# A change to a kernel

A Trainium2 kernel in raw Bass. Each change is traced through the code before it is run; then its result is given, and at the end why.

## The inputs

The reference program's inputs, by name, type and shape:

~~~text
x: float32 [4, 2048, 512]
ctx_1024: float32 [4, 77, 512]
mask_BxS2_bf0: bool [4, 77]
mask_BxS2_bk1: bool [4, 77]
g_xattn: float32 [2]
g_ffn: float32 [2]
L0_xattn_conv_w: float32 [4, 512, 512]
L0_xattn_conv_b: float32 [512]
L0_ffn_weight: float32 [512, 512]
L0_ffn_bias: float32 [512]
L1_xattn_U_w: float32 [512, 512]
L1_xattn_D_param: float32 [1, 512]
L1_ffn_Wr: float32 [512, 8]
L1_ffn_W1: float32 [8, 512, 2048]
L1_ffn_W2: float32 [8, 2048, 512]
~~~

## The kernel

This version passes the check below. Parts that the changes do not touch are left out, as marked.

~~~python
import math
from contextlib import ExitStack
import concourse.bass as bass
from concourse import mybir
F32 = mybir.dt.float32
F32R = mybir.dt.float32r
BF16 = mybir.dt.bfloat16
FP8 = mybir.dt.float8e4
I32 = mybir.dt.int32
U8 = mybir.dt.uint8
ALU = mybir.AluOpType
ACT = mybir.ActivationFunctionType
# ... lines 13 to 15 left out
def ds(start, size):
    return bass.ds(start, size)
def flamingo_two_layers(nc, x, ctx, kmask, g_xattn, g_ffn, conv_w, conv_b, ffn_w, ffn_b, u_w, d_param,
                        wr, w1, w2, out):
    B, S, D = x.shape
    L = ctx.shape[1]
# ... lines 22 to 25 left out
    G = T * P
    NG = B * S // G
    NQ = S // G
# ... lines 29 to 36 left out
    CT = CAP // P
    NC = E * CT
    CH = 2
# ... lines 40 to 44 left out
    CI = MAXC + 8
# ... lines 46 to 48 left out
    RING = 8
# ... lines 50 to 55 left out
    slot_d = nc.dram_tensor("slot_d", [P * NC, 2], F32, kind="Internal").ap()
# ... lines 57 to 59 left out
    with top:
# ... lines 61 to 70 left out
        bank = [top.enter_context(nc.psum_tensor(f"bank{i}", [P, 512], F32)) for i in range(8)]
        tables = sb("tables", [1, 2 * CI + 3 * (E + 1)], I32)
        chunk_col, unit_col = tables[0:1, 0:CI], tables[0:1, CI:2 * CI]
# ... lines 74 to 80 left out
        def tb(name, shape, dt):
            size = math.prod(shape[1:]) * {F32: 4, F32R: 4, I32: 4, BF16: 2, FP8: 1}[dt]
# ... lines 83 to 113 left out
        ohs, rpe, pos, posm, over, fl1, fl2 = (small("ohs", E), small("rpe", T, E), small("pos", T), small("posm", T, dt=I32),
                                               small("over", T), small("fl1", T), small("fl2", T))
        flat, posi = small("flat", T, dt=I32), small("posi", T, dt=I32)
        pay = small("pay", T, 2)
        inputs_end = 2 * KB * CN * 4
        tb("smalls_room", [P, inputs_end // 4 + 2 * NC - smalls_size[0] // 4], F32)
        assert smalls_size[0] == inputs_end + 2 * NC * 4
        with nc.sbuf_tensor("stage", [P, RING, 2, D], F32) as stage:
# ... lines 122 to 126 left out
        xdT_hi = tb("xdT_hi", [P, KB, G], F32R)
        xdT_lo = tb("xdT_lo", [P, KB, G], F32R)
# ... lines 129 to 137 left out
        a_n1, a_bh, a_sq, a_ch, a_uh, a_st, a_al, a_th, a_tt, a_sd, a_re, a_mc, a_md, a_lt = (
            sem("a_" + n) for n in ("n1", "bh", "sq", "ch", "uh", "st", "al", "th", "tt", "sd", "re", "mc", "md", "lt"))
        p_bt, p_bm, p_ct, p_cu, p_cs, p_cr, p_ca, p_co, p_la, p_lb, p_dp, p_lt = (
            sem("p_" + n) for n in ("bt", "bm", "ct", "cu", "cs", "cr", "ca", "co", "la", "lb", "dp", "lt"))
# ... lines 142 to 144 left out
        v_sm, v_scf, v_tl, v_x3, v_ys, v_la, v_re = (sem("v_" + n) for n in ("sm", "scf", "tl", "x3", "ys", "la", "re"))
        v_r, v_oh, v_pp, v_fl, v_pay, v_tok, v_flat = (sem("v_" + n) for n in ("r", "oh", "pp", "fl", "pay", "tok", "flat"))
        LN = 2 * T + 1
# ... lines 148 to 152 left out
        b_s, b_sm = bank[4], bank[7]
# ... lines 154 to 159 left out
        def wait(eng, s, value):
            if isinstance(value, int) and value <= 0:
                assert value == 0
                return
            eng.wait_ge(s, value)
        STAGES = 6
        STEPS = NG + STAGES - 1
        def final(g):
            return isinstance(g, int) and g == NG - 1
        def groups(t):
            if not isinstance(t, int):
# ... lines 171 to 180 left out
        with setup:
# ... lines 182 to 205 left out
            slot0 = st("slot0", [P, NC, 2], F32)
# ... lines 207 to 243 left out
            bank_of = {f"{name}{n}": at for name, banks in
                       (("xcT", (1, 2, 1, 2)), ("wd", (1, 2, 6, 0)), ("uw", (3, 4, 5, 7)), ("cxT", (6, 0, 3)), ("uq", (4, 5, 6, 0)))
                       for n, at in enumerate(banks)}
# ... lines 247 to 255 left out
        x2T_hi = tb("x2T_hi", [P, KB, G], F32R)
        x2T_lo = tb("x2T_lo", [P, KB, G], F32R)
        up_hi = tb("up_hi", [P, KB, G], F32R)
        up_lo = tb("up_lo", [P, KB, G], F32R)
# ... lines 260 to 268 left out
        sT = tb("sT", [L, G], F32)
        al = tb("al", [P, T, L], F32)
        alT_hi = tb("alT_hi", [L, G], F32R)
        alT_lo = tb("alT_lo", [L, G], F32R)
        lT = tb("lT", [2 * E, G], F32)
        zrow = lT[0:1, :]
        lq = small("lq", T, 4, E)
        e_w = [sem(f"e_w{i}") for i in range(RING)]
        e_split = [sem(f"e_split{i}") for i in range(RING)]
        w1v = w1.rearrange("e (k p) f -> (e k) p f", p=P)
        w2v = w2.rearrange("e f d -> (e f) d")
        def load_weight_block(sp, e, f):
            s = f % RING
# ... lines 282 to 287 left out
        def scratch(n):
            at = taken[0]
            taken[0] = at + n
            assert taken[0] <= 1536 - P
            return plan[:, at:at + n]
# ... lines 293 to 297 left out
        before = scratch((E + 1) * E)
# ... lines 299 to 309 left out
        with exp:
# ... lines 311 to 313 left out
            slots = eb("slots", [P, NC, 2], F32)
            eb("stage_room", [P, RING, 2, D], F32)
# ... lines 316 to 335 left out
            idx_t = eb("idx_t", [P, CH], I32)
            idx_x = eb("idx_x", [P, CH], I32)
            gates_of = eb("gates_of", [P, CH + 1], F32)
            gp, gpu = gates_of[:, 0:CH], gates_of[:, CH:CH + 1]
            idx_u = eb("idx_u", [P, 2], I32)
            idx_tu, idx_xu = idx_u[:, 0:1], idx_u[:, 1:2]
            e_slots, e_gt, e_gx, e_sc = sem("e_slots"), sem("e_gt"), sem("e_gx"), sem("e_sc")
# ... lines 343 to 348 left out
            u_gt, u_gx, u_sc, u_ix, u_it = (sem("u_" + n) for n in ("gt", "gx", "sc", "ix", "it"))
# ... lines 350 to 358 left out
            def w1_block(f):
                return stage[:, f % RING, 0, :].rearrange("p (k c) -> p k c", k=KB)
            def w2_block(f):
                return stage[:, f % RING, 1, :]
            def load(eng, ap, top_value, least=0):
                return nc.values_load(ap, engines=[eng.engine], min_val=least, max_val=top_value)
            def expert_units(eng, e):
                begin = load(eng, unit_first[:, ds(e, 1)], MAXU)
                end = load(eng, unit_first[:, ds(e + 1, 1)], MAXU, 1)
                return begin, end
            def expert_chunks(eng, e):
                begin = load(eng, chunk_first[:, ds(e, 1)], MAXC)
                last = load(eng, chunk_last[:, ds(e, 1)], MAXC)
                return begin, last
            def experts_on_sync(sp):
                def load_weights(e, done=0, end=FB):
                    for f in range(done, end):
                        s = f % RING
                        wait(sp, e_split[s], e * (2 * FB // RING) + 2 * (f // RING))
# ... lines 378 to 380 left out
                sp.dma_start(slots[:, :, :].rearrange("p c w -> p (c w)"),
                             slot_d.rearrange("(p c) w -> p (c w)", p=P)).then_inc(e_slots, 16)
                load_weights(0, RING)
                with sp.Fori(1, E) as e:
                    load_weights(e)
            def experts_on_gpsimd(pool, last_y):
                def fetch(dst, table, idx, s):
                    pool.indirect_dma_start(out=dst, out_offset=None, in_=table,
                                            in_offset=bass.IndirectOffsetOnAxis(ap=idx, axis=0),
                                            bounds_check=N, oob_is_err=False).then_inc(s, 16)
                def put(src, idx, s):
                    pool.indirect_dma_start(out=of, out_offset=bass.IndirectOffsetOnAxis(ap=idx, axis=0),
                                            in_=src, in_offset=None, bounds_check=N - 1,
                                            oob_is_err=False).then_inc(s, 16)
                def split_w1(e):
                    for f in range(FB):
                        pool.wait_ge(e_h1, e * FB + f + 1)
                        settled(pool)
                        fs = slice(f * P, f * P + P)
                        pool.tensor_tensor(w1_lo[:, :, fs], w1_block(f), w1_hi[:, :, fs].bitcast(F32),
                                           ALU.subtract).then_inc(e_split[f % RING], 1)
                def chunk_inputs(c):
                    at = load(pool, chunk_col[:, ds(c, 1)], NC - CH)
                    pool.tensor_copy(idx_t[:, :], slots[:, ds(at, CH), 0].bitcast(I32)).then_inc(e_it, 1)
                    pool.wait_ge(e_it, c + 1)
# ... lines 406 to 415 stand in the diff
                def unit(u):
                    pool.wait_ge(u_T, u + 1)
                    settled(pool)
                    unit_inputs(u + 1)
                    pool.wait_ge(u_out, u + 1)
                    settled(pool)
                    put(obu[:, :], idx_xu[:, 0:1], u_sc)
                    pool.wait_ge(u_sc, (u + 1) * 16)
                    settled(pool)
                    at = load(pool, unit_col[:, ds(u, 1)], NC - 1)
                    pool.tensor_copy(idx_xu[:, :], slots[:, ds(at, 1), 0].bitcast(I32)).then_inc(u_ix, 1)
                    pool.tensor_copy(gpu[:, :], slots[:, ds(at, 1), 1]).then_inc(u_ix, 1)
                    pool.wait_ge(u_ix, (u + 1) * 2)
                    settled(pool)
                    fetch(xgu[:, :], x3_d, idx_xu[:, 0:1], u_gx)
                def chunk(c):
                    pool.wait_ge(e_T, c + 1)
                    settled(pool)
                    chunk_inputs(c + 1)
                    pool.wait_ge(e_out, (c + 1) * CH)
                    settled(pool)
                    for i in range(CH):
                        put(ob[:, i, :], idx_x[:, i:i + 1], e_sc)
                    pool.wait_ge(e_sc, (c + 1) * (16 * CH))
                    settled(pool)
                    at = load(pool, chunk_col[:, ds(c, 1)], NC - CH)
                    pool.tensor_copy(idx_x[:, :], slots[:, ds(at, CH), 0].bitcast(I32)).then_inc(e_ix, 1)
                    pool.tensor_copy(gp[:, :], slots[:, ds(at, CH), 1]).then_inc(e_ix, 1)
                    pool.wait_ge(e_ix, (c + 1) * 2)
                    settled(pool)
                    for i in range(CH):
                        fetch(xg[:, i, :], x3_d, idx_x[:, i:i + 1], e_gx)
                pool.memset(idx_x[:, :], N).then_inc(e_ini, 1)
# ... lines 449 to 458 stand in the diff
                pool.wait_ge(s_x3, 16 * NG)
                pool.wait_ge(s_y, 16 * NG)
                pool.memset(ob[:, :, :], 0.0).then_inc(e_ini, 1)
                pool.wait_ge(e_ini, 4)
                with pool.Fori(0, E - 1) as e:
                    begin, end = expert_units(pool, e)
                    with pool.Fori(begin, end) as u:
                        unit(u)
                    first_c, last_c = expert_chunks(pool, e)
                    with pool.Fori(first_c, last_c) as c:
                        chunk(c)
                    chunk(last_c)
                    split_w1(e + 1)
                begin, end = expert_units(pool, E - 1)
                with pool.Fori(begin, end) as u:
                    unit(u)
                first_c, all_c = expert_chunks(pool, E - 1)
                with pool.Fori(first_c, all_c) as c:
                    chunk(c)
                pool.wait_ge(u_out, end + 1)
                settled(pool)
# ... lines 480 to 490 left out
            def experts_on_scalar(act):
                def chunk_inputs(c):
                    act.wait_ge(e_T, c + 1)
                    if not isinstance(c, int):
                        act.wait_ge(e_m1, c * FB)
                    for i in range(CH):
                        act.activation(inT_hi[:, :, i * P:i * P + P], tbk[i][:, :].rearrange("p (k c) -> p k c", k=KB),
                                       ACT.Copy).then_inc(e_ih, 1)
                def unit_inputs(u):
                    act.wait_ge(u_T, u + 1)
                    act.activation(uT_hi[:, :, :], unit_tb[:, :].rearrange("p (k c) -> p k c", k=KB),
                                   ACT.Copy).then_inc(u_ih, 1)
                def first_high(which, f):
                    s = f % RING
                    act.wait_ge(e_w[s], 32 * (f // RING + 1))
                    if which == 1:
                        act.wait_ge(p_cu, KB * NG)
                        act.activation(w1_hi[:, :, f * P:f * P + P], w1_block(f), ACT.Copy).then_inc(e_h1, 1)
                    else:
                        act.wait_ge(v_x3, T * (NG - T + f // T + 1))
                        act.activation(w2_hi[:, f, :], w2_block(f), ACT.Copy).then_inc(e_h2, 1)
                def split_high(e, f, last):
                    s = f % RING
                    act.wait_ge(e_w[s], e * (32 * (FB // RING)) + 32 * (f // RING + 1))
                    act.wait_ge(e_m2, last * FB + f + 1)
                    act.activation(w1_hi[:, :, f * P:f * P + P], w1_block(f), ACT.Copy).then_inc(e_h1, 1)
                    act.activation(w2_hi[:, f, :], w2_block(f), ACT.Copy).then_inc(e_h2, 1)
                def opening_chunk(u):
                    act.wait_ge(o_T, u + 1)
                    for i in range(CH):
                        act.activation(inT_hi[:, :, i * P:i * P + P], acc[i][:, :].rearrange("p (k c) -> p k c", k=KB),
                                       ACT.Copy).then_inc(o_ih, 1)
                def unit(u, opening=False):
# ... lines 524 to 527 left out
                    def turned(q):
                        act.wait_ge(u_tr, u * NF + NF + q + 1)
                        act.wait_ge(u_m2, u * NF + NF + q - 1)
                        act.activation(huT_hi[:, q % 2, :, :], turned_bank[q % 2][:, :].rearrange("p (f c) -> p f c", f=FQ),
                                       ACT.Copy).then_inc(u_hh, 1)
# ... lines 533 to 539 left out
                    unit_inputs(u + 1)
# ... lines 541 to 543 left out
                def chunk(c, following=None):
                    for f in range(FB):
                        act.wait_ge(e_m1, c * FB + f + 1)
                        act.activation(part[:, f % 2, :], hb[f % 4][:, CN:2 * CN], ACT.Copy).then_inc(e_part, 1)
# ... lines 548 to 557 left out
                def experts():
                    act.sem_inc(u_h, NF)
                    for f in range(RING + 2, RING + 4):
# ... lines 561 to 564 left out
                    unit_inputs(0)
                    act.wait_ge(g_y, T * NG)
                    act.dma_start(of[ds((NG - 1) * G, G), :].rearrange("(j p) e -> p j e", p=P),
                                  y[:, :, :]).then_inc(s_y, 16)
                    for f in range(RING + 4, FB):
# ... lines 570 to 596 left out
            def experts_on_tensor(pe):
# ... lines 598 to 608 left out
                def weights(e, f):
                    pe.wait_ge(e_split[f % RING], e * (2 * FB // RING) + 2 * (f // RING + 1))
                def unit(e, u, c):
                    def hidden(q):
# ... lines 613 to 615 left out
                        qs = slice(q * FQ * P, q * FQ * P + FQ * P)
# ... lines 617 to 662 left out
                def first_product(f):
                    fs = slice(f * P, f * P + P)
# ... lines 665 to 672 left out
                def second_product(f):
                    for i in range(CH):
                        js = slice(i * P, i * P + P)
# ... lines 676 to 679 left out
                def chunk(e, c, end, following=None):
                    begin_next = end_next = first_next = last_next = None
                    for f in range(FB + BEHIND):
                        if following is not None:
                            if f == 3:
                                begin_next = load(pe, unit_first[:, ds(following, 1)], MAXU)
                            if f == 6:
                                end_next = load(pe, unit_first[:, ds(following + 1, 1)], MAXU, 1)
                            if f == 9:
                                first_next = load(pe, chunk_first[:, ds(following, 1)], MAXC)
                            if f == 12:
                                last_next = load(pe, chunk_last[:, ds(following, 1)], MAXC)
# ... lines 692 to 731 left out
            def experts_on_vector(dve):
                def chunk_inputs(c):
                    for i in range(CH):
                        dve.wait_ge(e_ih, c * CH + i + 1)
                        dve.tensor_tensor(inT_lo[:, :, i * P:i * P + P], tbk[i][:, :].rearrange("p (k c) -> p k c", k=KB),
                                          inT_hi[:, :, i * P:i * P + P].bitcast(F32), ALU.subtract).then_inc(e_il, 1)
                def unit_inputs(u):
                    dve.wait_ge(u_ih, u + 1)
                    dve.tensor_tensor(uT_lo[:, :, :], unit_tb[:, :].rearrange("p (k c) -> p k c", k=KB),
                                      uT_hi[:, :, :].bitcast(F32), ALU.subtract).then_inc(u_il, 1)
                def split_w2(e, f):
                    dve.wait_ge(e_h2, e * FB + f + 1)
                    dve.tensor_tensor(w2_lo[:, f, :], w2_block(f), w2_hi[:, f, :].bitcast(F32),
                                      ALU.subtract).then_inc(e_split[f % RING], 1)
                LAG = BEHIND + 2
                def opening_chunk(u):
                    for i in range(CH):
                        dve.wait_ge(o_ih, u * CH + i + 1)
                        dve.tensor_tensor(inT_lo[:, :, i * P:i * P + P], acc[i][:, :].rearrange("p (k c) -> p k c", k=KB),
                                          inT_hi[:, :, i * P:i * P + P].bitcast(F32), ALU.subtract).then_inc(o_il, 1)
                def unit(u, opening=False):
                    def turned(q):
                        dve.wait_ge(u_hh, u * NF + q + 1)
                        dve.tensor_tensor(huT_lo[:, q % 2, :, :],
                                          turned_bank[q % 2][:, :].rearrange("p (f c) -> p f c", f=FQ),
                                          huT_hi[:, q % 2, :, :].bitcast(F32), ALU.subtract).then_inc(u_hl, 1)
# ... lines 758 to 760 left out
                    unit_inputs(u + 1)
# ... lines 762 to 769 left out
                def chunk(c, following=None):
                    for f in range(FB):
# ... lines 772 to 775 left out
                        dve.scalar_tensor_tensor(out=hT_lo[:, f % 4, :], in0=hb[f % 4][:, 0:CN], scalar=0.0,
                                                 in1=hT_hi[:, f % 4, :].bitcast(F32), op0=ALU.max, op1=ALU.subtract
# ... lines 778 to 790 left out
                def first_low(which, f):
                    fs = slice(f * P, f * P + P)
                    if which == 1:
                        dve.wait_ge(e_h1, f + 1)
                        dve.wait_ge(p_cs, NG)
                        dve.tensor_tensor(w1_lo[:, :, fs], w1_block(f), w1_hi[:, :, fs].bitcast(F32),
                                          ALU.subtract).then_inc(e_split[f % RING], 1)
# ... lines 798 to 804 left out
                def experts():
# ... lines 806 to 808 left out
                    unit_inputs(0)
                    for f in range(RING, FB):
# ... lines 811 to 839 left out
        def _(sp):
            def rows(r0, n):
                return xf[ds(r0, n), :]
            def load_group(b, q):
                g = b * NQ + q
                r = b * S + q * G
# ... lines 846 to 850 left out
                sp.dma_start(xs[:, 0:T - 1, :],
                             rows(r + shift, G - P).rearrange("(j p) d -> p j d", p=P)).then_inc(s_xs, 16)
                m = {1: KEEP_A - (HALF - P), 3: (S - L) - (S - P)}.get(q, P // 2)
                m0, m1 = m // 16 * 16 - 16 * (m % 16 == 0), m + (P - m) // 16 * 16 - 16 * ((P - m) % 16 == 0)
                last_rows = lambda at, n: rows(r + shift + G - P + at, n)
                rest = {1: lambda at, n: comp_d[ds(b * TC + at - m, n), :],
                        3: lambda at, n: ctx.rearrange("b l d -> (b l) d")[ds(b * L + at - m, n), :]}.get(q, last_rows)
                for at, end, source in ((0, m0, last_rows), (m0, m, last_rows), (m, m1, rest), (m1, P, rest)):
                    sp.dma_start(xs[at:end, T - 1, :], source(at, end - at)).then_inc(s_xs, 16)
                wait(sp, s_x, 16 * g)
                settled(sp)
                if not isinstance(g, int) or g >= T:
                    wait(sp, v_x3, T * (g - 3))
                    settled(sp)
                sp.dma_start(X[:, q * T:q * T + T, :], rows(r, G).rearrange("(j p) d -> p j d", p=P)).then_inc(s_x, 16)
# ... lines 866 to 934 left out
            for f in range(RING):
                if f == 0:
                    sp.wait_ge(g_x1, T * NG)
                if f == RING // 4:
                    sp.wait_ge(p_bt, T * NG)
                if f == RING // 2:
# ... lines 941 to 944 left out
        def _(pool):
            def scatter_slots(g):
                wait(pool, v_flat, g + 1)
                settled(pool)
                for j in range(T):
                    pool.indirect_dma_start(
                        out=slot_d, out_offset=bass.IndirectOffsetOnAxis(ap=flat[:, j:j + 1], axis=0),
                        in_=pay[:, j, :], in_offset=None, bounds_check=P * NC - 1, oob_is_err=False).then_inc(s_slot, 16)
# ... lines 953 to 1003 left out
            pool.memset(slot0[:, :, 0:1].bitcast(I32), N).then_inc(k_pool, 1)
# ... lines 1005 to 1017 left out
            def context_low():
                pool.wait_ge(l_cx, 32)
                for b in range(B):
                    pool.wait_ge(k_act, act_at[f"cxhi{b}"])
                    pool.tensor_tensor(cx_hl[:, b, 1, :], cx[:, b, :], cx_hl[:, b, 0, :].bitcast(F32),
                                       ALU.subtract).then_inc(k_cxlo, 1)
# ... lines 1024 to 1047 left out
        def _(act):
# ... lines 1049 to 1059 left out
            def squares(x, g, total, nm, sq, s, added, told, spare):
                wait(act, added, T * (g + 1))
                act.activation(nm[:, :], total[:, :], ACT.Copy, scale=-1.0 / D).then_inc(told, 1)
# ... lines 1063 to 1079 left out
            def late(g):
                return isinstance(g, int) and g >= LATE
            def body(z, a, b, c, d, e, beside=(None, None)):
# ... lines 1083 to 1094 left out
                def quantised_hi(j):
# ... lines 1096 to 1100 left out
                    act.activation(xdT_hi[:, :, j * P:j * P + P],
                                   q_banks[j % 2][:, :].rearrange("p (k i) -> p k i", k=KB), ACT.Copy).then_inc(a_bh, 1)
                def second_hi(j):
                    if b is None:
                        return
                    if j == 0:
                        wait(act, p_cu, KB * b)
                        wait(act, p_lt, b)
                    wait(act, p_ct, T * b + j + 1)
                    act.activation(x2T_hi[:, :, j * P:j * P + P],
                                   x_banks[j][:, :].rearrange("p (k i) -> p k i", k=KB), ACT.Copy).then_inc(a_ch, 1)
                if e is not None:
                    er = e * G
                    xe = (e % 2) * T
                if d is not None:
                    wait(act, v_sm, 3 * d + 2)
                    settled(act)
                    for j in range(T):
                        act.activation(al[:, j, :], p_sc[:, j, :], ACT.Exp, bias=nbx[:, j:j + 1],
                                       scale=rs_c[:, ds((d % T) * T + j, 1)], accum_out=ssm[:, j:j + 1]).then_inc(a_al, 1)
                if final(d):
                    chances()
                if d is not None:
# ... lines 1124 to 1130 stand in the diff
                    wait(act, p_bt, T * a)
                    normed("b", n1, lambda j: X[:, ds((a % T) * T + j, 1), :], a_n1)
                if not final(d):
                    chances()
                if e is not None:
                    wait(act, v_ys, 3 * e + 1)
                    wait(act, s_t, 16 * e)
                    settled(act)
                    for j in range(T):
                        act.activation(tt[:, j, :], x3[:, ds(xe + j, 1), :], ACT.Identity, bias=nb_d[:, j:j + 1],
                                       scale=rs_d[:, j:j + 1]).then_inc(a_tt, 1)
                    wait(act, a_tt, T * (e + 1))
                    act.dma_start(t_d[ds(er, G), :].rearrange("(j p) e -> p j e", p=P), tt[:, :, :]).then_inc(s_t, 16)
                    if not final(e):
                        if d is not None:
                            wait(act, v_x3, T * d + 1)
                        act.dma_start(x3_d[ds(er, G), :].rearrange("(j p) e -> p j e", p=P),
                                      x3[:, ds(xe, T), :]).then_inc(s_x3, 16)
                up(0)
                if final(e):
                    for f in range(2):
                        high(1, f + RING)
                        high(2, f + RING)
                if e is not None and not final(e):
                    wait(act, g_y, T * (e + 1))
                    act.dma_start(of[ds(er, G), :].rearrange("(j p) e -> p j e", p=P), y[:, :, :]).then_inc(s_y, 16)
                if b is not None:
                    squares(lambda j: X[:, ds((b % T) * T + j, 1), :], b, sum_c, nm_c, sq_c, a_sq, v_x2, a_mc, junk)
                if final(c):
                    for f in range(RING // 2):
                        high(2, f)
                up(1)
                if final(c):
                    for f in range(RING // 2, RING):
# ... lines 1165 to 1167 left out
                if c is not None:
                    wait(act, p_lt, c + 1)
                    wait(act, p_la, c)
                    act.activation(lT[:, :], p_lT, ACT.Copy).then_inc(a_lt, 1)
# ... lines 1172 to 1174 left out
                opening = isinstance(a, int) and a < 2
# ... lines 1176 to 1188 left out
                if c is not None:
                    wait(act, p_cs, c + 1)
                    wait(act, p_cr, c)
                    act.activation(sT[:, :], b_s[0:L, :], ACT.Identity, bias=maskb[:, ds(c, 1)]).then_inc(a_st, 1)
                if final(c):
                    high(1, 0)
                if final(d):
                    for f in range(1, RING):
# ... lines 1197 to 1202 left out
                if final(d):
                    act.wait_ge(v_x3, T * NG)
                    act.dma_start(x3_d[ds(d * G, G), :].rearrange("(j p) e -> p j e", p=P),
# ... lines 1206 to 1216 left out
            act.activation(onesr[:, :], onesf[:, :], ACT.Copy).then_inc(k_act, 1)
            act.wait_ge(l_uf, 16)
            for k in range(KB):
                act.activation(uf[:, k, :], uf[:, k, :], ACT.Copy, accum_out=us[:, k:k + 1]).then_inc(k_act, 1)
            act.wait_ge(k_act, act_at[f"us{KB - 1}"])
            act.activation(unm[:, :], us[:, :], ACT.Copy, scale=-1.0 / D).then_inc(k_act, 1)
            act.activation(umean[:, :], us[:, :], ACT.Copy, scale=1.0 / D).then_inc(k_act, 1)
            act.wait_ge(k_act, act_at["unm"])
            def centred_and_linear():
                for k in range(KB):
                    act.wait_ge(k_pe, pe_at[f"wd{k}"])
                    act.activation(wd_hi[:, k, :], bank[bank_of[f"wd{k}"]][:, :], ACT.Copy).then_inc(k_act, 1)
# ... lines 1229 to 1231 left out
            def projection_high():
                for k in range(KB):
                    act.wait_ge(k_pe, pe_at[f"uw{k}"])
                    act.activation(uw_hi[:, k, :], bank[bank_of[f"uw{k}"]][:, :], ACT.Copy).then_inc(k_act, 1)
            body(*groups(1), beside=(centred_and_linear, projection_high))
            for n in range(CXN):
                act.wait_ge(k_pe, pe_at[f"cxT{n}"])
                act.activation(cx_turned(cxT_hi, n), bank[bank_of[f"cxT{n}"]][:, 0:cx_width(n)], ACT.Copy).then_inc(k_act, 1)
            act.wait_ge(l_cx, 32)
            for b in range(B):
                act.activation(cx_hl[:, b, 0, :], cx[:, b, :], ACT.Copy).then_inc(k_act, 1)
            def key_sums():
                act.wait_ge(k_pe, pe_at["anyk"])
                act.activation(keysum[:, :], bank[bank_of["keysum"]][:, 0:B * L], ACT.Copy).then_inc(k_act, 1)
# ... lines 1246 to 1256 left out
            act.activation(wr_hl[:, :, 0:E], wr_c[:, :, :], ACT.Copy).then_inc(k_act, 1)
# ... lines 1258 to 1260 left out
            act.activation(cwr[:, :, 0:E], cwf[:, :, :], ACT.Copy).then_inc(k_act, 1)
# ... lines 1262 to 1264 left out
        def _(pe):
# ... lines 1266 to 1269 left out
            def split_terms(l_hi, l_lo, r_hi, r_lo):
                return [(l_hi, r_hi), (l_hi, r_lo), (l_lo, r_hi)]
            def turn(dst_bank, src, j):
                for k in range(KB):
                    last = pe.transpose(dst_bank[:, k * P:k * P + P], src[:, j, k * P:k * P + P], ident[:, :])
                return last
            def body(z, a, b, c, d, e, beside=None):
                def linear(j, ks=range(KB)):
                    if b is None:
                        return
                    js = slice(j * P, j * P + P)
                    for k in ks:
                        if k == 0:
                            wait(pe, v_bl, T * b + (j + 3 if j < 2 else j + 1))
                            if j >= 2:
                                wait(pe, v_x2, T * b + j - 1)
                        for n, (l, r) in enumerate(split_terms(xdT_hi[:, k, js], xdT_lo[:, k, js],
                                                               wd_hi[:, k, :], wd_lo[:, k, :])):
                            last = pe.matmul(l_banks[j % 2][:, :], l, r, start=(k == 0 and n == 0),
                                             stop=(k == KB - 1 and n == 2))
                        if k == KB - 1:
                            last.then_inc(p_bm, 1)
# ... lines 1292 to 1299 stand in the diff
                        if d > 0:
                            wait(pe, v_r, 7 * (d - 1) + 1)
                    if j >= 2:
                        wait(pe, v_x3, T * d + j - 1)
                    elif c is not None:
                        wait(pe, v_cl, T * c + j + 1)
                    js = slice(j * P, j * P + P)
                    product(o_banks[j % 2][:, :], split_terms(alT_hi[:, js], alT_lo[:, js], cxb[:, 0, :], cxb[:, 1, :])
                            ).then_inc(p_co, 1)
                    pe.matmul(q_lb[:, j, :], alT_hi[:, js], cwr[:, d // NQ, :], start=True, stop=False, skip_group_check=True)
                    last = pe.matmul(q_lb[:, j, :], alT_lo[:, js], cwr[:, d // NQ, :], start=False, stop=True,
                                     skip_group_check=True)
                    if j == T - 1:
                        last.then_inc(p_lb, 1)
                def logits(k):
                    if k == 0 and b is not None:
                        wait(pe, v_x2, T * b + 3)
                    if k == 0 and c == 0:
                        wait(pe, k_dve, dve_at["wrlo"])
                    for part in (x2T_hi, x2T_lo):
                        last = pe.matmul(p_lT, wr_hl[:, k, :], part[:, k, :], start=(k == 0 and part is x2T_hi),
# ... lines 1321 to 1331 left out
                def project(h, beside=None):
# ... lines 1333 to 1340 left out
                    hs = slice(h * P, h * P + P)
# ... lines 1342 to 1350 left out
                def turn_second(j):
# ... lines 1352 to 1354 left out
                    if j == 0 and isinstance(b, int) and b < 2:
# ... lines 1356 to 1397 left out
                if d is not None:
                    for j in range(T):
                        wait(pe, a_al, T * d + j + 1)
                        last = pe.transpose(b_s[0:L, j * P:j * P + P], al[:, j, :], ident[:, :])
# ... lines 1402 to 1406 left out
                attend(0)
                linear(3, range(1, KB))
                attend(1)
                if not draining:
                    project(0)
                attend(2)
                if not draining:
                    project(1, logits)
                attend(3)
                project(2)
                turn_logits()
                if beside is not None:
                    beside()
                turn_quantised(0)
                turn_quantised(1)
                project(3)
                turn_quantised(2)
                turn_quantised(3)
                for j in range(T):
                    turn_second(j)
                if c is not None:
# ... lines 1428 to 1434 stand in the diff
            def transposes(step, pieces):
                for dst, src in pieces:
                    last = pe.transpose(bank[bank_of[step]][:, dst], src, ident[0:src.shape[0], 0:src.shape[0]])
                last.then_inc(k_pe, 1)
            pe.wait_ge(k_pool, POOL_STEPS)
            pe.wait_ge(ready, 1)
            pe.wait_ge(k_dve, dve_at[f"xn{B - 1}"])
            for k in range(KB):
                if k >= 2:
                    pe.wait_ge(k_dve, dve_at[f"xcT{k - 2}"])
                transposes(f"xcT{k}", [(slice(b * CW, b * CW + CW), xc[:, b, k * P:k * P + P]) for b in range(B)])
            pe.wait_ge(k_dve, dve_at["xcT3"])
            for r in range(RATE):
                pe.wait_ge(l_cw[r], 16)
                half_r = (cw_a, cw_b)[r // (RATE // 2)]
                for k in range(KB):
                    last = pe.matmul(bank[7][0:B * TC, :], xcT[:, k, r:B * CW:RATE], half_r[:, r % (RATE // 2), k, :],
                                     start=(r == 0 and k == 0), stop=(r == RATE - 1 and k == KB - 1))
            last.then_inc(k_pe, 1)
            pe.wait_ge(k_wdq, KB)
            for k in range(KB):
                transposes(f"wd{k}", [(slice(n * P, n * P + P), wf[:, n, k * P:k * P + P]) for n in range(KB)])
            pe.wait_ge(k_act, act_at[f"uc{KB - 1}"])
            for k in range(KB):
                if k == KB - 1:
                    pe.wait_ge(k_dve, dve_at["comp"])
                transposes(f"uw{k}", [(slice(h * P, h * P + P), uf[:, h, k * P:k * P + P]) for h in range(KB)])
# ... lines 1462 to 1464 left out
            for n in range(CXN):
                pe.wait_ge(k_dve, dve_at[("wd2", "wd3", "uw0")[n]])
                transposes(f"cxT{n}", [(slice((i - CXP * n) * L, (i - CXP * n) * L + L), cx[:, i % B, i // B * P:i // B * P + P])
                                       for i in range(CXP * n, min(CXP * n + CXP, KB * B))])
            def keys():
# ... lines 1470 to 1482 left out
                for h in range(KB):
                    hs = slice(h * P, h * P + P)
# ... lines 1485 to 1508 left out
        def _(dve):
# ... lines 1510 to 1528 left out
            def slots_of(g):
# ... lines 1530 to 1539 left out
                dve.scalar_tensor_tensor(out=fl1[:, :], in0=posm[:, :], scalar=NC - 1.0 / P, in1=fl2[:, :],
# ... lines 1541 to 1546 left out
                dve.tensor_copy(pay[:, :, 0].bitcast(I32), tokid[:, :]).then_inc(v_pay, 1)
                dve.tensor_scalar(flat[:, :], fl1[:, :], float(E * CT) - 1.0 / P, None, ALU.add).then_inc(v_flat, 1)
                wait(dve, v_pay, 2 * g + 2)
                dve.tensor_scalar(tokid[:, :], tokid[:, :], float(G), None, ALU.add).then_inc(v_tok, 1)
            def late(g):
                return isinstance(g, int) and g >= LATE
            def body(z, a, b, c, d, e, beside=(None, None, None)):
                per_expert = lambda v, n=E: v[:, :].unsqueeze(2).to_broadcast([P, T, n])
                parts_at = lambda at: lq[:, :, at:at + 2, :].rearrange("p j w e -> p j (w e)")
# ... lines 1556 to 1567 left out
                def add_attention(j):
                    if d is None:
                        return
                    if j == 0:
                        wait(dve, v_scf, d + 1)
                        wait(dve, a_md, min(d, LATE) if isinstance(d, int) else d)
                        if not isinstance(d, int) or d >= 2:
# ... lines 1575 to 1616 left out
                def late_stats(j, at=NG - 1):
                    if not isinstance(d, int) or d != at:
# ... lines 1619 to 1627 left out
                def up_rest(h):
# ... lines 1629 to 1633 left out
                    dve.scalar_tensor_tensor(out=up_lo[:, h, :], in0=u_banks[h % 2][:, :], scalar=0.0,
                                             in1=up_hi[:, h, :].bitcast(F32), op0=ALU.max, op1=ALU.subtract
                                             ).then_inc(v_ul, 1)
                def turned_rest(banks, hi, lo, g, j, ready_hi, s):
# ... lines 1638 to 1640 left out
                    dve.tensor_tensor(lo[:, :, j * P:j * P + P], banks[j % len(banks)][:, :].rearrange("p (k i) -> p k i", k=KB),
                                      hi[:, :, j * P:j * P + P].bitcast(F32), ALU.subtract).then_inc(s, 1)
# ... lines 1643 to 1647 left out
                def first_scale():
# ... lines 1649 to 1651 left out
                    s, at = v_ln["a"], (LN + 2) * z + 2 * T
# ... lines 1653 to 1658 left out
                    wait(dve, s, at + 1)
# ... lines 1660 to 1671 left out
                    positions()
                if final(d):
                    scaled_logits()
                    scale_of_y()
                    positions()
                    routed()
                add_linear(0)
                filling = isinstance(b, int) and b < 2
                if filling:
                    add_linear(1)
                if isinstance(c, int) and c == 0:
                    for j in range(T):
                        turned_rest(x_banks, x2T_hi, x2T_lo, c, j, a_ch, v_cl)
                if beside[2] is not None:
                    beside[2]()
                if a is not None:
                    moments("b", a, lambda j: tile_of(a, j), g_x1)
                if not filling:
                    add_linear(1)
                if a is not None:
                    shift("b", a)
# ... lines 1693 to 1700 stand in the diff
                    dve.tensor_scalar(scf[:, :], srd[:, :], gx[:, ds(d, 1)], None, ALU.mult).then_inc(v_scf, 1)
                if not final(d) and not final(e):
                    scale_of_y()
                if final(c):
                    routed()
                add_linear(2)
                add_attention(0)
                late_stats(0)
                if final(e):
                    positions()
                    routed()
                    scale_of_y()
                elif d is not None and not final(c) and not final(d):
                    positions()
                    routed()
                add_linear(3)
                add_attention(1)
                late_stats(1)
                if a is not None:
                    for j in range(T):
                        wait(dve, a_n1, T * a + j + 1)
# ... lines 1722 to 1750 left out
                opening = isinstance(a, int) and a < 2
# ... lines 1752 to 1766 left out
                if not isinstance(b, int) or b > 0:
# ... lines 1768 to 1783 left out
                if d is not None:
# ... lines 1785 to 1787 left out
                    dve.tensor_tensor(rd[:, :, :], lg[:, :, :], per_expert(rmx), ALU.subtract).then_inc(v_r, 1)
# ... lines 1789 to 1814 left out
            def low_part(name, lo, hi):
                dve.wait_ge(k_act, act_at[name])
                step(name, dve.tensor_tensor(lo, bank[bank_of[name]][:, 0:lo.shape[1]], hi.bitcast(F32), ALU.subtract))
# ... lines 1818 to 1825 left out
            for b in range(B):
                step(f"xn{b}", dve.tensor_scalar(xc[:, b, :], xc[:, b, :], xmv[:, b, 0:1], xrs[:, b:b + 1],
                                                 ALU.subtract, ALU.mult))
# ... lines 1829 to 1878 left out
            def keys_low_and_masks():
                for h in range(KB):
                    dve.wait_ge(k_act, act_at[f"uqhi{h}"])
                    step(f"uqlo{h}", dve.scalar_tensor_tensor(out=uq_hl[:, :, 1, h, :],
                                                              in0=uqf[:, h, :].rearrange("p (b l) -> p b l", b=B),
                                                              scalar=dp[:, h:h + 1], in1=uq_hl[:, :, 0, h, :].bitcast(F32),
                                                              op0=ALU.mult, op1=ALU.subtract))
                dve.wait_ge(k_act, act_at["wrhi"])
                step("wrlo", dve.tensor_tensor(wr_hl[:, :, E:2 * E], wr_c[:, :, :], wr_hl[:, :, 0:E].bitcast(F32), ALU.subtract))
# ... lines 1888 to 1905 left out
            step("cwlo", dve.tensor_tensor(cwr[:, :, E:2 * E], cwf[:, :, :], cwr[:, :, 0:E].bitcast(F32), ALU.subtract))
# ... lines 1907 to 1922 left out
            chain(dve.scalar_tensor_tensor(out=units_of, in0=odd, scalar=1.0, in1=even, op0=ALU.add, op1=ALU.subtract))
# ... lines 1924 to 1932 left out
                                               op0=ALU.is_gt, op1=ALU.mult))
            chain(dve.tensor_reduce(first, by(below, E), AX.X, ALU.add))
            chain(dve.tensor_scalar(coef[:, 0:E - 1], chunks_of[:, 0:E - 1], -float(CH), float(CT), ALU.mult, ALU.add))
            chain(dve.scalar_tensor_tensor(out=coef[:, E - 1:2 * E - 2], in0=chunks_of[:, 1:E], scalar=float(CH),
                                           in1=units_of[:, 0:E - 1], op0=ALU.mult, op1=ALU.subtract))
            chain(dve.tensor_tensor(coef[:, E - 1:2 * E - 2], coef[:, E - 1:2 * E - 2], coef[:, 0:E - 1], ALU.add))
            chain(dve.tensor_scalar(shift0, chunks_of[:, 0:1], float(CH), None, ALU.mult))
            for i in (1, 0):
                span = (E - 1) * CI
                hit_i = by(hit[:, i * span:i * span + span], CI)
                at_i = first[:, i * (E + 1) + 1:i * (E + 1) + E]
                moved_i = moved[:, i * CI:i * CI + CI]
                chain(dve.tensor_tensor(hit_i, cidx.unsqueeze(1).to_broadcast([1, E - 1, CI]),
                                        at_i.unsqueeze(2).to_broadcast([1, E - 1, CI]), ALU.is_ge))
                chain(dve.tensor_tensor(hit_i, hit_i, coef[:, i * (E - 1):(i + 1) * (E - 1)].unsqueeze(2)
                                        .to_broadcast([1, E - 1, CI]), ALU.mult))
                chain(dve.tensor_reduce(moved_i, hit[:, i * span:i * span + span].rearrange("o (e c) -> o c e", c=CI),
                                        AX.X, ALU.add))
                if i == 1:
                    chain(dve.scalar_tensor_tensor(out=moved_i, in0=cidx, scalar=shift0[:, 0:1], in1=moved_i,
                                                   op0=ALU.add, op1=ALU.add))
# ... lines 1954 to 1963 stand in the diff
                    chain(dve.tensor_scalar(chunk_col, moved_i, float(NC - CH), None, ALU.min))
            chain(dve.tensor_copy(chunk_first, first[:, 0:E + 1]))
            chain(dve.tensor_scalar(chunk_last[:, 0:E - 1], first[:, 1:E], -1.0, None, ALU.add))
            chain(dve.tensor_copy(chunk_last[:, E - 1:E], first[:, E:E + 1]))
            assert n[0] == PLANNED
            experts()
        token_block.close()
_INS = ["x", "ctx_1024", "mask_BxS2_bk1", "g_xattn", "g_ffn", "L0_xattn_conv_w", "L0_xattn_conv_b",
        "L0_ffn_weight", "L0_ffn_bias", "L1_xattn_U_w", "L1_xattn_D_param", "L1_ffn_Wr", "L1_ffn_W1", "L1_ffn_W2"]
def kernel(**inputs):
    import numpy as _np
    import concourse.bacc as _bacc
    from concourse import mybir as _mybir
    from concourse.bass_utils import run_bass_kernel_spmd as _run
    nc = _bacc.Bacc("TRN2", target_bir_lowering=False, num_devices=1)
    arrays, args = {}, []
    for name in _INS:
        a = _np.ascontiguousarray(inputs[name])
        arrays[f"in_{name}_dram"] = a
        args.append(nc.dram_tensor(f"in_{name}_dram", a.shape, _mybir.dt.from_np(a.dtype), kind="ExternalInput").ap())
    shape = tuple(inputs["x"].shape)
# ... lines 1985 to 1988 left out
~~~

## The check

Each version is built for the chip and then run in the instruction-level simulator with its race detector on. The run must end, and the outputs must be finite and agree with the reference within bounds. A version can fail by a data race, a semaphore race, a deadlock, NaN or inf, wrong values, a read of memory that it has not written, or a refusal by the build. The simulator fills memory that was never written with NaN and refuses most reads of bytes that still belong to an earlier tile.

## Change 1, to the kernel above

~~~diff
--- before.py
+++ after.py
@@ -406,10 +406,10 @@
                     settled(pool)
                     for i in range(CH):
                         fetch(tg[:, i, :], t_d, idx_t[:, i:i + 1], e_gt)
-                def unit_inputs(u, at=None):
-                    if at is None:
+                def unit_inputs(u):
+                    if not isinstance(u, int):
                         at = load(pool, unit_col[:, ds(u, 1)], NC - 1)
-                    pool.tensor_copy(idx_tu[:, :], slots[:, ds(at, 1), 0].bitcast(I32)).then_inc(u_it, 1)
+                        pool.tensor_copy(idx_tu[:, :], slots[:, ds(at, 1), 0].bitcast(I32)).then_inc(u_it, 1)
                     pool.wait_ge(u_it, u + 1)
                     settled(pool)
                     fetch(tgu[:, :], t_d, idx_tu[:, 0:1], u_gt)
@@ -449,10 +449,8 @@
                 pool.memset(idx_xu[:, :], N).then_inc(e_ini, 1)
                 pool.memset(obu[:, :], 0.0).then_inc(e_ini, 1)
                 pool.wait_ge(c_v, UNITS_PLANNED)
-                at = load(pool, unit_col[:, ds(0, 1)], NC - 1)
-                pool.wait_ge(e_slots, 16)
                 pool.wait_ge(s_t, 16 * NG)
-                unit_inputs(0, at)
+                unit_inputs(0)
                 last_y()
                 pool.wait_ge(c_v, PLANNED)
                 chunk_inputs(0)
@@ -1124,7 +1122,9 @@
                     wait(act, p_ca, d + 1)
                     wait(act, p_co, T * d)
                     wait(act, p_lb, d)
-                    act.activation(alT_hi[:, :], b_s[0:L, :], ACT.Copy).then_inc(a_th, 1)
+                    for i in range(2):
+                        cs = slice(i * G // 2, i * G // 2 + G // 2)
+                        act.activation(alT_hi[:, cs], b_s[0:L, cs], ACT.Copy).then_inc(a_th, 1)
                 if a is not None:
                     rstd("b", a)
                     wait(act, v_ln["b"], LN * (a + 1))
@@ -1292,8 +1292,9 @@
                 def attend(j):
                     if d is None:
                         return
+                    if j % 2 == 0:
+                        wait(pe, v_tl, 2 * d + j // 2 + 1)
                     if j == 0:
-                        wait(pe, v_tl, d + 1)
                         wait(pe, s_cx, 16 * (d // NQ + 1))
                         if d == 0:
                             wait(pe, k_dve, dve_at["cwlo"])
@@ -1428,7 +1429,7 @@
                     wait(pe, v_ul, KB * (c + 1))
                     wait(pe, s_uq, 16 * (c // NQ + 1))
                     if c >= 1:
-                        wait(pe, v_tl, c)
+                        wait(pe, v_tl, 2 * c)
                     product(b_s[0:L, :], [term for h in range(KB) for term in
                                           split_terms(uq[:, 0, h, :], uq[:, 1, h, :], up_hi[:, h, :], up_lo[:, h, :])]
                             ).then_inc(p_cs, 1)
@@ -1693,8 +1694,11 @@
                 if not final(d):
                     scaled_logits()
                 if d is not None:
-                    wait(dve, a_th, d + 1)
-                    dve.tensor_tensor(alT_lo[:, :], b_s[0:L, :], alT_hi[:, :].bitcast(F32), ALU.subtract).then_inc(v_tl, 1)
+                    for i in range(2):
+                        cs = slice(i * G // 2, i * G // 2 + G // 2)
+                        wait(dve, a_th, 2 * d + i + 1)
+                        dve.tensor_tensor(alT_lo[:, cs], b_s[0:L, cs], alT_hi[:, cs].bitcast(F32),
+                                          ALU.subtract).then_inc(v_tl, 1)
                     wait(dve, a_al, T * (d + 1))
                     dve.reciprocal(srd[:, :], ssm[:, :]).then_inc(v_sm, 1)
                     wait(dve, v_sm, 3 * d + 3)
@@ -1954,10 +1958,14 @@
                     chain(dve.tensor_scalar(unit_col, moved_i, float(NC - 1), None, ALU.min))
                     chain(dve.tensor_copy(unit_first, first[:, E + 1:2 * E + 2]))
                     assert n[0] == UNITS_PLANNED
+                    at = load(dve, unit_col[:, ds(0, 1)], NC - 1)
                     for f in range(RING):
                         low(1, f)
                         if f >= 2:
                             low(2, f)
+                        if f == RING // 2 - 1:
+                            dve.wait_ge(e_slots, 16)
+                            dve.tensor_copy(idx_tu[:, :], slots[:, ds(at, 1), 0].bitcast(I32)).then_inc(u_it, 1)
                 else:
                     chain(dve.scalar_tensor_tensor(out=moved_i, in0=cidx, scalar=float(CH), in1=moved_i,
                                                    op0=ALU.mult, op1=ALU.add))
~~~

### Trace

1. The diff, in order.
- Pool `unit_inputs`: an integer `u` no longer loads `at` or copies into `idx_tu`. It only waits on `u_it` and fetches.
- Pool opening: the load of `unit_col[0]` and `wait_ge(e_slots, 16)` are removed.
- ACT: the `alT_hi` copy out of `b_s` (bank 4) becomes two column halves, so `a_th` rises by 2 per group.
- PE `attend`: waits `v_tl` at j = 0 and j = 2, with value `2*d + j//2 + 1`.
- PE key product: `v_tl` value goes from `c` to `2*c`.
- DVE: the `alT_lo` subtraction becomes two halves, with `a_th` wait `2*d+i+1`.
- DVE plan: loads `at`, and at f = 3 waits `e_slots` and copies `slots` into `idx_tu`, incrementing `u_it`.

2. Counts on `u_it`. DVE raises it 0 to 1. `unit_inputs(0)` waits `u_it >= 1`. In `unit(u)`, a register `u` makes `unit_inputs(u + 1)` load, copy and wait `u + 2`. Trip 0 reaches 2 and waits 2, trip 1 reaches 3 and waits 3, and trip 10 reaches 12 and waits 12. Could DVE's increment and a Pool increment meet the same wait in either order? Pool issues its first increment only after its own wait for 1, so the two sources are ordered. Could `u + 1` be an integer? The printed callers sit in `pool.Fori`, and 0 is the only literal.

3. Removed wait on `e_slots`. Pool still reads `slots` in `chunk_inputs(0)` and later. It passes `u_it >= 1` first, and DVE's increment is attached to a copy placed behind `dve.wait_ge(e_slots, 16)`. The chain is DMA, DVE wait, DVE copy completion, Pool wait, so the slot data has landed. The old `c_v` wait for `UNITS_PLANNED` remains, and `c_v, PLANNED` remains before `chunk_inputs(0)`.

4. New DVE load. `unit_col` is written by `chain(dve.tensor_scalar(unit_col, ...))`, followed by another chained operation. Is the write complete when the sequencer reads it? Same-engine order alone does not make it visible. `chain` receives an instruction already issued, and only its body, left out, can add the increment and wait. The assertion `n[0] == UNITS_PLANNED` shows that it counts steps. At least the write of `unit_col` is separated from the load by the chained `unit_first` copy. The index is bounded by `NC - 1`, and `ds(at, 1)` stays inside `slots`. `load`, `slots`, `idx_tu` and `u_it` are all defined in the enclosing function before the engine bodies.

5. DVE copy operands. It has one SBUF input of [P, 1] int32 view and one SBUF int32 output, which is legal. An integer up to N is copied between equal dtypes, as Pool did before. `idx_tu` is column 0 of `idx_u`, and Pool's memset touches `idx_xu`, column 1, so these are disjoint bytes. Which earlier buffer occupied those bytes rests on layout lines left out. Pool already writes the neighbouring column before its `s_t` wait.

6. Can the new DVE wait close a cycle? `e_slots` comes from SP's slots DMA, issued before `load_weights(0, RING)`. Its `slot_d` contents come from Pool scatters that need `v_flat`, produced by DVE in `slots_of` before the planning. The first eight weight blocks are issued by SP earlier, behind `g_x1`, `p_bt` and similar token-phase counts. No printed requirement of the slots DMA needs `low(1, 4)` or later DVE work. Lines 378 to 380 and 941 to 944 are left out. Pool then waits `s_t` and `u_it`, neither of which DVE's wait depends on.

7. The halves. With `alT_hi` shaped [L, G] and four 128-column blocks, G = 512, so the halves are 0:256 and 256:512. `i * G // 2` gives 0 and 256. For d = 0, ACT brings `a_th` to 1 and 2, and DVE waits 1 and 2. For d = 1, DVE waits 3 and 4. For d = NG-1, it waits 2NG-1 and 2NG.

8. PE reads. For d = 0, j = 0 waits `v_tl >= 1` and reads columns 0:128, and j = 1 reads 128:256, both in the first half. j = 2 waits 2 and reads 256:384, and j = 3 reads up to 512. The `alT_hi` columns are covered transitively, because DVE's half i waited for ACT's half i. At d = 5 the waits are 11 and 12. ACT overwrites `alT_hi` only after `p_co >= T*d` and `p_lb >= d`. DVE overwrites `alT_lo` only after ACT's new `a_th`, so it inherits those waits.

9. Bank 4 reuse. The product for c overwrites `b_s`, and it waits `v_tl >= 2*c`. At c = 1 that is both halves of group 0. At c = NG-1 it is 2(NG-1). Since d trails c by one, this covers the last DVE read of the bank, and ACT's reads through it.

10. Do ACT and DVE now read bank 4 together? ACT's second half follows its first with no wait between. DVE starts its first half at `a_th >= 2d+1`. Both touch `b_s[0:L, ...]`, in one 2 KiB bank and the same quadrants, at disjoint columns. The Trainium skill's PSUM page says that two engines reading one bank × quadrant collide on silicon even at disjoint columns, and the old full-copy wait prevented that. This is a genuine hardware hazard and nothing in the new lines orders the two reads.

11. Whether the check catches that. Compare a pair already in the code. `logits`, inside `project(1, logits)`, leads to ACT's `lT` copy from `p_lT` after `p_lt`. PE goes on to `attend(3)`, writing `q_lb` behind only `v_x3 >= T*d + 2`. With `b_s` and `b_sm` fixed and pairs of banks for the other products, `p_lT` and `q_lb` plausibly share `b_sm`. Their definitions are left out. If so, the passing run already tolerates different engines in one bank at disjoint bytes. By bytes, the new pair is read against read, with no conflicting write.

12. Other users of the changed semaphores. Every printed wait on `v_tl` and `a_th` is rescaled. Any wait in the left-out lines cannot be judged. All outputs keep the same arithmetic, and every half is fully covered.

13. Weighing. Values, counts and liveness close. The riskiest access is DVE reading `b_s[0:L, 0:256]` while ACT reads columns 256:512. No line closes it at bank level. At byte level it is harmless, since `v_tl >= 2*c` holds back the next write. The new `idx_tu` read is closed by `u_it >= 1`. The forecast is a pass, with a bank conflict as the main way to be wrong.

Verdict before the run: it passes the check (chance of passing: 63 in 100).

### Result

The version failed with a data race.

~~~text
PsumBankConflict: PSUM bank conflict (core 0): DVE READ(bank4) and the earlier Activation READ(bank4) both use PSUM bank 4, partitions 0-31, and nothing orders them: the earlier instruction is Activation instruction #752 and engine DVE is only synchronized with Activation instructions through #751.
Prior Instruction I-3054 : ACT Activation out=[dt.float32r@alT_hi_set+256:[[512, 77], [1, 256]]] in=[dt.float32@bank4_set+256:[[512, 77], [1, 256]], 0, 1, 0] func=ActivationFunctionType.Copy  update:S[a_th]++1
Current Instruction I-16349 : DVE TensorTensor wait:S[a_th]>=27 out=[dt.float32r@alT_lo_set:[[512, 77], [1, 256]]] in=[dt.float32@bank4_set:[[512, 77], [1, 256]], dt.float32@alT_hi_set:[[512, 77], [1, 256]]] op=AluOpType.subtract  update:S[v_tl]++1
~~~

## Trying a fix

Step 10 found it. The prior read is ACT's second half (`alT_hi` +256, #752); DVE's first half waits `a_th` >= 27, `2 * d + i + 1` at d = 13, i = 0, which covers only #751. DVE must await both ACT halves, 28, before reading bank 4.

~~~diff
--- before.py
+++ after.py
@@ -1697,5 +1697,5 @@
                     for i in range(2):
                         cs = slice(i * G // 2, i * G // 2 + G // 2)
-                        wait(dve, a_th, 2 * d + i + 1)
+                        wait(dve, a_th, 2 * d + 2)
                         dve.tensor_tensor(alT_lo[:, cs], b_s[0:L, cs], alT_hi[:, cs].bitcast(F32),
                                           ALU.subtract).then_inc(v_tl, 1)
~~~

ACT raises `a_th` to exactly 2d+2 per group without needing `v_tl` of that group, so the new wait is reachable and orders both ACT reads before either DVE read. PE's halved `v_tl` waits stay valid, and `2 * c` still guards the next write. The remaining risk is a second fault hidden so far: the early DVE write of `idx_tu`, whose bytes' earlier owner is not printed, or a left-out wait on `a_th` or `v_tl`. Chance of passing: 77 in 100.

The patched version passed the check.

The pass confirms that awaiting both ACT copies removes the reported conflict, in the simulator, as the patched version was not run on a chip. It cures the fault. Given up is the overlap of ACT's second copy with DVE's first subtraction; PE may still start on the first half of `alT_lo`. The ACT split in two now serves no printed wait: one copy with one increment and a DVE wait of `d + 1` would do.

## Why change 1 failed

Two engines may not use one PSUM bank and quadrant unordered, even to read disjoint columns: the message and the Trainium skill's PSUM page say so. Before the change, one ACT copy and one DVE wait kept the engines apart. On that page, ScalarE reads against VectorE reads raised `PSUM_COLLISION` on 20 of 20 executes, and colliding readers mostly get wrong data. This kernel on a chip: not run.

The trace in hindsight. Step 10 found the exact pair and said that nothing in the new lines orders it. Step 11 then discarded it: "By bytes, the new pair is read against read, with no conflicting write." It assumed, without checking, that the detector judges bytes. The check lists a data race without saying that PSUM is judged by bytes, and the page cited in step 10 counts reads against reads.

Step 11 also leaned on "plausibly share `b_sm`" for `p_lT` and `q_lb`, whose definitions are not printed, and drew from it that the passing run "tolerates" such sharing. That has no support. Step 13 repeated the error with "At byte level it is harmless" and cited `v_tl >= 2*c`, which guards the later PE write and not the two reads.

The counts in steps 7 to 9 hold, and the `v_tl` waits of steps 8 and 9 stand unchanged in the patched version. The `a_th` waits left the pair open in every group, but the message reports it at d = 13. Whether other waits, such as those in left-out lines, order the earlier groups cannot be read from the printed code. The move of the `idx_tu` copy to DVE stays in the patched version, which passed, so the doubts in steps 4 to 6 are not the fault.

To carry over. When a PSUM copy is split so that a second engine can start on the first part, check whether the first engine's next part still uses the same bank and quadrant. If it does, a wait has to order that part against the second engine's access: disjoint columns and read against read do not make it safe.
